# A change to a kernel

A Trainium2 kernel in Tile for eight cores. Each change is traced through the code before it is run; then its result is given, and at the end why.

## The inputs

From the reference program:

~~~python
kernel_name = 'mk_seq_preln_d1_jaxref_r4_cc7249'
~~~

The reference program's inputs, by name, type and shape, before any split over the cores:

~~~text
L0_attn_x: bfloat16 [16, 512, 256]
L0_attn_Wq: bfloat16 [256, 256]
L0_attn_bq: bfloat16 [256]
L0_attn_Wk: bfloat16 [256, 256]
L0_attn_bk: bfloat16 [256]
L0_attn_Wv: bfloat16 [256, 256]
L0_attn_bv: bfloat16 [256]
L0_attn_Wo: bfloat16 [256, 256]
L0_ffn_router_w: bfloat16 [8, 256]
L0_ffn_router_b: bfloat16 [8]
L0_ffn_temperature: bfloat16 [1]
L0_ffn_wg: bfloat16 [8, 256, 512]
L0_ffn_wp: bfloat16 [8, 256, 512]
L0_ffn_wo: bfloat16 [8, 512, 256]
~~~

## The kernel

This version passes the check below.

~~~python
from concourse import bass, mybir
from concourse.masks import make_identity
from concourse.libnrt import PhysicalAddress, get_dma_mask_from_physical, logical_to_physical_core_id
FP = mybir.dt.float32
BF = mybir.dt.bfloat16
U32 = mybir.dt.uint32
A = mybir.ActivationFunctionType
O = mybir.AluOpType
X = mybir.AxisListType.X
CAP = 192
def input_shard_spec():
    return {"L0_attn_x": (("core_a", "core_b", "hbm"), None, None)}
def kernel(tc, ins, outs):
    nc = tc.nc
    v, s, g_, pe = nc.vector, nc.scalar, nc.gpsimd, nc.tensor
    x = ins["L0_attn_x"]
    out = outs[0]
    ALL = [list(range(8))]
    with tc.sbuf_pool(name="const", bufs=1) as cp, tc.sbuf_pool(name="work", bufs=2) as wp_, \
            tc.psum_pool(name="pm", bufs=2) as pm:
        ES = {mybir.EngineType.PE, mybir.EngineType.Activation, mybir.EngineType.DVE}
        ordered = tc.manual_schedule(engines=ES | {mybir.EngineType.Pool})
        ordered.__enter__()
        early = tc.manual_schedule(engines={mybir.EngineType.SP})
        early.__enter__()
        xs = cp.tile([128, 8, 256], BF, name="xs")
        wn = {}
        for nm in ("k", "q"):
            wn[nm] = cp.tile([128, 2, 256], BF, name="wn" + nm)
        def ldx(eng, c0, n):
            b = c0 // 4
            eng.dma_start(out=xs[:, c0:c0 + n, :], in_=x[b].rearrange("(c p) e -> p c e", p=128)[:, c0 - 4 * b:c0 - 4 * b + n, :])
        def ldw(eng, t, nm):
            eng.dma_start(out=t[:], in_=ins[nm][:, :].rearrange("(c p) e -> p c e", p=128))
        ldx(nc.sync, 0, 2)
        ldx(s, 2, 2)
        ldw(nc.sync, wn["q"], "L0_attn_Wq")
        ldw(s, wn["k"], "L0_attn_Wk")
        wv_n = cp.tile([128, 2, 256], BF, name="wvn")
        bqk = cp.tile([4, 2, 4, 32], BF, name="bqk")
        bv = cp.tile([128, 256], BF, name="bv")
        ident = cp.tile([128, 128], BF, name="ident")
        make_identity(nc, ident[:])
        halfc = cp.tile([128, 4], FP, name="halfc")
        g_.memset(halfc[:], -0.5)
        v.memset(bqk[:], 0.0)
        for k, nm in enumerate(("q", "k")):
            nc.sync.dma_start(out=bqk[:, k, :, 0:16], in_=ins["L0_attn_b" + nm][:].rearrange("(g i d) -> g i d", g=4, i=4))
        ldw(nc.sync, wv_n, "L0_attn_Wv")
        warm = cp.tile([128, 4], FP, name="warm")
        s.activation(warm[:], halfc[:], A.Exp)
        nc.sync.dma_start(out=bv[:], in_=ins["L0_attn_bv"][:].partition_broadcast(128))
        ldx(nc.sync, 4, 4)
        wo_n = cp.tile([128, 2, 256], BF, name="won")
        nc.sync.dma_start(out=wo_n[:], in_=ins["L0_attn_Wo"][:, :].rearrange("(c p) e -> p c e", p=128))
        rb = cp.tile([128, 8], BF, name="rb")
        nc.sync.dma_start(out=rb[:], in_=ins["L0_ffn_router_b"][:].partition_broadcast(128))
        tmp = cp.tile([128, 1], BF, name="tmp")
        nc.sync.dma_start(out=tmp[:], in_=ins["L0_ffn_temperature"][:].partition_broadcast(128))
        rw_n = cp.tile([8, 256], BF, name="rwn")
        nc.sync.dma_start(out=rw_n[:], in_=ins["L0_ffn_router_w"][:, :])
        xrT = []
        for b in range(2):
            t = cp.tile([128, 2, 512], BF, name=f"xrT{b}")
            nc.sync.dma_start_transpose(out=t[:], in_=x[b])
            xrT.append(t)
        wg = cp.tile([128, 8, 2, 512], BF, name="wg")
        wpp = cp.tile([128, 8, 2, 512], BF, name="wpp")
        wo = cp.tile([128, 8, 4, 256], BF, name="wo")
        for e in range(8):
            nc.sync.dma_start(out=wg[:, e], in_=ins["L0_ffn_wg"][e].rearrange("(c p) f -> p c f", p=128))
            nc.sync.dma_start(out=wpp[:, e], in_=ins["L0_ffn_wp"][e].rearrange("(c p) f -> p c f", p=128))
            nc.sync.dma_start(out=wo[:, e], in_=ins["L0_ffn_wo"][e].rearrange("(c p) f -> p c f", p=128))
        ind = cp.tile([128, 4], FP, name="ind")
        sel4 = ident[:].rearrange("p (a b) -> p a b", a=4)
        augq = cp.tile([128, 512], BF, name="augq")
        augk = cp.tile([128, 512], BF, name="augk")
        v.memset(augq[:], 0.0)
        wT = {}
        for nm in ("k", "q"):
            wT[nm] = cp.tile([128, 2, 16, 32], BF, name="wT" + nm)
            v.memset(wT[nm][:, :, :, 16:32], 0.0)
        for r in (16, 17, 18):
            v.tensor_reduce(ind[:, r - 16:r - 15], sel4[:, :, r], X, O.add)
        v.tensor_scalar(augk[:], augq[:], ind[:, 2:3], None, O.add)
        v.tensor_copy(augq[:, 0:1], ind[:, 0:1])
        v.tensor_copy(augq[:, 511:512], ind[:, 1:2])
        v.tensor_scalar(augk[:, 511:512], ind[:, 0:1], -4.0e9, ind[:, 2:3], O.mult, O.add)
        v.tensor_scalar(augk[:, 0:1], ind[:, 1:2], -4.0e9, ind[:, 2:3], O.mult, O.add)
        aug = {"q": augq, "k": augk}
        bqkf = {nm: cp.tile([128, 4], FP, name=f"bf{nm}") for nm in ("q", "k")}
        identf = cp.tile([128, 128], FP, name="identf")
        ones = cp.tile([128, 128], FP, name="ones")
        onesb = cp.tile([128, 128], BF, name="onesb")
        io8i = cp.tile([128, 8], mybir.dt.int32, name="io8i")
        io8 = cp.tile([128, 8], FP, name="io8")
        base8 = cp.tile([128, 8], FP, name="base8")
        triu = cp.tile([128, 128], BF, name="triu")
        ioci = cp.tile([128, CAP], mybir.dt.int32, name="ioci")
        ioc = cp.tile([128, CAP], BF, name="ioc")
        def late_consts():
            for b in range(2):
                g_.memset(vA[b][:, :, :, 16:17], 1.0)
            g_.memset(onesb[:], 1.0)
            g_.tensor_copy(identf[:], ident[:])
            g_.memset(ones[:], 1.0)
            g_.iota(io8i[:], pattern=[[1, 8]], base=0, channel_multiplier=0)
            g_.tensor_copy(io8[:], io8i[:])
            g_.tensor_scalar(base8[:], io8[:], float(CAP), None, O.mult)
            g_.memset(triu[:], 1.0)
            g_.affine_select(out=triu[:], in_=triu[:], pattern=[[1, 128]], base=0, channel_multiplier=-1, compare_op=O.is_gt, fill=0.0)
            g_.iota(ioci[:], pattern=[[1, CAP]], base=0, channel_multiplier=0)
            g_.tensor_copy(ioc[:], ioci[:])
        invT = cp.tile([128, 1], FP, name="invT")
        sumrw = cp.tile([128, 8], FP, name="sumrw")
        rwT = cp.tile([128, 2, 8], BF, name="rwT")
        woT = cp.tile([128, 2, 272], BF, name="woT")
        wvT = cp.tile([128, 2, 256], BF, name="wvT")
        def mm(shape, dt=FP, nm="mm"):
            return pm.tile(list(shape), dt, name=nm, tag="mm")
        def prep_qk(nm, eng):
            pt = mm([128, 2, 256], BF)
            for c in range(2):
                for f in range(2):
                    pe.transpose(pt[:, c, 128 * f:128 * f + 128], wn[nm][:, f, 128 * c:128 * c + 128], ident[:])
            src = pt[:].rearrange("p c (h d) -> p c h d", h=16)
            (s.copy if eng is s else v.tensor_copy)(wT[nm][:, :, :, 0:16], src)
        def prep_v():
            pt = mm([128, 2, 256], BF)
            for c in range(2):
                for f in range(2):
                    pe.transpose(pt[:, c, 128 * f:128 * f + 128], wv_n[:, f, 128 * c:128 * c + 128], ident[:])
            v.tensor_copy(wvT[:], pt[:])
        def prep_o():
            pt = mm([128, 2, 256], BF)
            for c in range(2):
                for f in range(2):
                    pe.transpose(pt[:, c, 128 * f:128 * f + 128], wo_n[:, f, 128 * c:128 * c + 128], ident[:])
            v.tensor_copy(woT[:, :, 0:256], pt[:])
            ptr = mm([128, 2, 8], BF)
            for c in range(2):
                pe.transpose(ptr[:, c, :], rw_n[:, 128 * c:128 * c + 128], ident[0:8, 0:8])
            v.tensor_copy(rwT[:], ptr[:])
        def prep_r():
            pM = mm([128, 3, 8])
            for c in range(2):
                for f in range(2):
                    pe.matmul(pM[:, c, :], wo_n[:, f, 128 * c:128 * c + 128], rwT[:, f, :], start=f == 0, stop=f == 1)
            for f in range(2):
                pe.matmul(pM[:, 2, :], onesb[:], rwT[:, f, :], start=f == 0, stop=f == 1)
            mh = wp_.tile([128, 2, 8], FP, name="mh")
            v.tensor_copy(woT[:, :, 256:264], pM[:, 0:2, :])
            v.tensor_copy(mh[:], woT[:, :, 256:264])
            v.tensor_tensor(woT[:, :, 264:272], pM[:, 0:2, :], mh[:], O.subtract)
            v.tensor_copy(sumrw[:], pM[:, 2, :])
            v.tensor_scalar(invT[:], tmp[:], 0.1, None, O.max)
            v.reciprocal(invT[:], invT[:])
        def lnstats(src):
            st = wp_.tile([128, 4, 6], FP, name="st")
            mv = wp_.tile([128, 4, 2], FP, name="mv")
            rs = wp_.tile([128, 4], FP, name="rs")
            for c in range(4):
                v.bn_stats(st[:, c, :], src[:, c, :])
                v.bn_aggr(mv[:, c, :], st[:, c, :])
            g_.tensor_scalar(rs[:], mv[:, :, 1], 1e-5, None, O.add)
            g_.tensor_tensor(rs[:], rs[:], halfc[:], O.pow)
            return mv, rs
        def lnapply(src, dst, mv, rs, eng):
            for c in range(4):
                eng.tensor_scalar(dst[:, c, :], src[:, c, :], mv[:, c, 0:1], rs[:, c:c + 1], O.subtract, O.mult)
        def tr_tok(src, dst, copy):
            pt = mm([128, 2, 512], BF)
            for e in range(2):
                for c in range(4):
                    pe.transpose(pt[:, e, 128 * c:128 * c + 128], src[:, c, 128 * e:128 * e + 128], ident[:])
            copy(dst[:], pt[:])
        ap_cm = tc.sbuf_pool(name="att", bufs=1)
        ap_ = ap_cm.__enter__()
        qT, kT, vA, xT1 = [], [], [], []
        for b in range(2):
            qT.append(ap_.tile([128, 4, 512], BF, name=f"qt{b}"))
            kT.append(ap_.tile([128, 4, 512], BF, name=f"kt{b}"))
            va = ap_.tile([128, 4, 16, 17], BF, name=f"va{b}")
            vA.append(va)
            xT1.append(ap_.tile([128, 2, 512], BF, name=f"xT{b}"))
        def ln1(b, eng):
            xn = ap_.tile([128, 4, 256], BF, name="xn", bufs=1)
            src = xs[:, 4 * b:4 * b + 4]
            lnapply(src, xn, *lnstats(src), eng)
            return xn
        def qk(b, gi, nm, cuts=(0, 512)):
            dst = qT[b] if nm == "q" else kT[b]
            ps = mm([128, 512])
            for c in range(2):
                pe.matmul(ps[:], wT[nm][:, c, 4 * gi:4 * gi + 4, :].rearrange("p a b -> p (a b)"), xT1[b][:, c, :], start=c == 0, stop=c == 1)
            for lo, hi in zip(cuts, cuts[1:]):
                v.scalar_tensor_tensor(dst[:, gi, lo:hi], ps[:, lo:hi], bqkf[nm][:, gi:gi + 1], aug[nm][:, lo:hi], O.add, O.add)
        def vproj(b, t2):
            ps = mm([128, 2, 256])
            for t in range(2):
                for c in range(2):
                    pe.matmul(ps[:, t, :], xT1[b][:, c, 128 * (2 * t2 + t):128 * (2 * t2 + t) + 128], wvT[:, c, :], start=c == 0, stop=c == 1)
            v.tensor_tensor(vA[b][:, 2 * t2:2 * t2 + 2, :, 0:16], ps[:].rearrange("p t (h d) -> p t h d", h=16),
                            bv[:].rearrange("p (h d) -> p h d", h=16).unsqueeze(1).to_broadcast([128, 2, 16, 16]), O.add)
        mine = [cp.tile([128, 1024], BF, name=f"mine{b}") for b in range(2)]
        rcp = cp.tile([128, 2, 4, 2, 8], FP, name="rcp")
        attk = [cp.tile([128, 4, 256], BF, name=f"attk{b}") for b in range(2)]
        def scores(u, pr):
            b, gi, kc = u
            ps = psc.tile([128, 2, 512], FP, name="ps", tag="ps")
            for j in range(2):
                r = 32 * (2 * pr + j)
                pe.matmul(ps[:, j, :], kT[b][r:r + 32, gi, 128 * kc:128 * kc + 128], qT[b][r:r + 32, gi, :],
                          start=True, stop=True, tile_position=(r, 0))
            return ps
        def expo(ps):
            p = ap_.tile([128, 2, 512], BF, name="p", bufs=15)
            s.activation(p[:], ps[:], A.Exp, scale=0.25)
            return p
        po = [None]
        def pv(m, q, pts):
            b, gi, pr, j = m // 4, m % 4, q // 2, q % 2
            if not j:
                po[0] = mm([128, 4, 2, 17])
            o = po[0]
            for t in range(4):
                for k in range(4):
                    pe.matmul(o[:, t, j, :], pts[k][pr][:, j, 128 * t:128 * t + 128], vA[b][:, k, 4 * gi + 2 * pr + j, :],
                              start=k == 0, stop=k == 3)
            if j:
                rc = rcp[:, b, gi, pr, :].rearrange("p (t i) -> p t i", t=4)
                v.reciprocal(rc, o[:, :, :, 16])
                h = 4 * gi + 2 * pr
                v.tensor_tensor(attk[b][:, :, 16 * h:16 * h + 32].rearrange("p t (i d) -> p t i d", i=2), o[:, :, :, 0:16],
                                rc.unsqueeze(3).to_broadcast([128, 4, 2, 16]), O.mult)
        def wt(nm, shape=(128, 4, 8), dt=FP):
            return wp_.tile(list(shape), dt, name=nm)
        def b4(a):
            return a.unsqueeze(2).to_broadcast([128, 4, 8])
        def b8(a):
            return a.unsqueeze(1).to_broadcast([128, 4, 8])
        res = [None, None]
        state = [{}, {}]
        def after(b, tail):
            ev = s.copy if tail else v.tensor_copy
            st = state[b]
            def keep(key, make):
                if key not in st:
                    st[key] = make()
                return st[key]
            def s_att():
                st["aT"] = wp_.tile([128, 2, 512], BF, name="aT", bufs=1)
                tr_tok(attk[b], st["aT"], ev)
                keep("x1", lambda: wp_.tile([128, 4, 256], FP, name="x1"))
                keep("L", lambda: wt("L"))
                keep("st", lambda: wt("st", (128, 4, 6)))
                keep("mv", lambda: wt("mv", (128, 4, 2)))
                keep("rs", lambda: wt("rs", (128, 4)))
                keep("xn", lambda: wp_.tile([128, 4, 256], BF, name="xn2"))
            def s_wo(ts):
                def go():
                    for t in ts:
                        ps = (tm if tail else mm)([128, 272])
                        for c in range(2):
                            pe.matmul(ps[:], st["aT"][:, c, 128 * t:128 * t + 128], woT[:, c, :], start=c == 0, stop=False)
                        for c in range(2):
                            pe.matmul(ps[:, 256:264], xrT[b][:, c, 128 * t:128 * t + 128], rwT[:, c, :], start=False, stop=c == 1 and not tail)
                        if tail:
                            pe.matmul(ps[:, 0:256], ident[:], xs[:, 4 * b + t, :], start=False, stop=True)
                            s.copy(st["x1"][:, t, :], ps[:, 0:256])
                        else:
                            v.tensor_tensor(st["x1"][:, t, :], ps[:, 0:256], xs[:, 4 * b + t, :], O.add)
                        v.tensor_reduce(st["L"][:, t, :], ps[:, 256:272].rearrange("p (a e) -> p e a", a=2), X, O.add)
                        v.bn_stats(st["st"][:, t, :], ps[:, 0:256] if tail else st["x1"][:, t, :])
                        v.bn_aggr(st["mv"][:, t, :], st["st"][:, t, :])
                return go
            def s_ln():
                mv, rs, L = st["mv"], st["rs"], st["L"]
                g_.tensor_scalar(rs[:], mv[:, :, 1], 1e-5, None, O.add)
                g_.tensor_tensor(rs[:], rs[:], halfc[:], O.pow)
                t1 = wt("t1")
                v.tensor_tensor(t1[:], b4(mv[:, :, 0]), b8(sumrw[:]), O.mult)
                v.tensor_tensor(L[:], L[:], t1[:], O.subtract)
                v.tensor_tensor(L[:], L[:], b4(rs[:]), O.mult)
                v.tensor_tensor(L[:], L[:], b8(rb[:]), O.add)
                rm = wt("rm", (128, 4))
                v.tensor_reduce(rm[:], L[:], X, O.max)
                v.tensor_tensor(L[:], L[:], b4(rm[:]), O.subtract)
                lnapply(st["x1"], st["xn"], mv, rs, g_)
                g_.tensor_tensor(st["x1"][:], st["x1"][:], st["xn"][:], O.add)
            def s_c1():
                pt = mm([8, 4, 128])
                for t in range(4):
                    pe.transpose(pt[:, t, :], st["L"][:, t, :], identf[:])
                keep("cm", lambda: wt("cm", (8, 1)))
                v.tensor_reduce(st["cm"][:], pt[:].rearrange("p a b -> p (a b)"), X, O.max)
            def s_c2():
                pcm = mm([128, 8])
                pe.matmul(pcm[:], st["cm"][:].to_broadcast([8, 128]), identf[0:8, 0:8], start=True, stop=True)
                L = st["L"]
                v.tensor_tensor(L[:], L[:], b8(pcm[:]), O.subtract)
                keep("K", lambda: wt("K"))
                s.activation(st["K"][:], L[:], A.Exp, scale=invT[:])
                keep("r", lambda: wt("rsk", (128, 4)))
                keep("c", lambda: wt("csk", (128, 8)))
                keep("G", lambda: wt("G"))
                keep("R", lambda: wt("R", dt=BF))
                v.tensor_reduce(st["r"][:], st["K"][:], X, O.add)
                v.reciprocal(st["r"][:], st["r"][:])
                v.tensor_tensor(st["R"][:], st["K"][:], b4(st["r"][:]), O.mult)
            def s_it(it):
                def go():
                    K, r, c, G = st["K"], st["r"], st["c"], st["G"]
                    pc = mm([128, 8])
                    for t in range(4):
                        pe.matmul(pc[:], onesb[:], st["R"][:, t, :], start=t == 0, stop=t == 3)
                    v.reciprocal(c[:], pc[:])
                    v.tensor_tensor(G[:], K[:], b8(c[:]), O.mult)
                    if it < 2:
                        v.tensor_reduce(r[:], G[:], X, O.add)
                        v.reciprocal(r[:], r[:])
                        v.tensor_tensor(st["R"][:], K[:], b4(r[:]), O.mult)
                    else:
                        s_m()
                return go
            def s_m():
                r, G = st["r"], st["G"]
                v.tensor_tensor(G[:], G[:], b4(r[:]), O.mult)
                m8 = keep("m8", lambda: wt("m8"))
                ix = wt("ix", dt=U32)
                for t in range(4):
                    v.max(m8[:, t, :], G[:, t, :])
                for t in range(4):
                    v.max_index(ix[:, t, :], m8[:, t, :], G[:, t, :])
                ixf = wt("ixf", (128, 4, 2))
                v.tensor_copy(ixf[:], ix[:, :, 0:2])
                o1 = keep("o1", lambda: wt("o1"))
                m = keep("m", lambda: wt("m", dt=BF))
                v.tensor_tensor(o1[:], b8(io8[:]), b4(ixf[:, :, 0]), O.is_equal)
                v.tensor_tensor(m[:], b8(io8[:]), b4(ixf[:, :, 1]), O.is_equal)
                v.tensor_tensor(m[:], o1[:], m[:], O.add)
                keep("oh", lambda: [wp_.tile([128, 4, 2, CAP], BF, name=f"oh{k}") for k in range(4)])
            def s_top():
                G, m, m8 = st["G"], st["m"], st["m8"]
                pr = mm([128, 4, 8])
                pe.matmul(pr[:], triu[:], m[:], start=True, stop=False)
                for d in range(1, 4):
                    pe.matmul(pr[:, d:4, :], onesb[:], m[:, 0:4 - d, :], start=False, stop=d == 3)
                rk = keep("rk", lambda: wt("rk"))
                v.scalar_tensor_tensor(rk[:], pr[:], 1.0, m[:], O.add, O.mult)
                v.tensor_scalar(rk[:], rk[:], -1.0, None, O.add)
                s_oh(0)()
                q = wt("q", (128, 4))
                v.tensor_reduce(q[:], G[:], X, O.add)
                v.tensor_scalar(q[:], q[:], 1e-8, 1e-8, O.add, O.mult)
                v.tensor_tensor(q[:], q[:], m8[:, :, 0], O.add)
                v.tensor_tensor(q[:], q[:], m8[:, :, 1], O.add)
                v.reciprocal(q[:], q[:])
                gk = keep("gk", lambda: wt("gk", (128, 4, 2)))
                v.tensor_tensor(gk[:], m8[:, :, 0:2], q[:].unsqueeze(2).to_broadcast([128, 4, 2]), O.mult)
                gw = keep("gw", lambda: wt("gw", dt=BF))
                v.tensor_tensor(G[:], G[:], m[:], O.mult)
                v.tensor_tensor(gw[:], G[:], b4(q[:]), O.mult)
                keep("idx", lambda: wt("idx", (128, 2, 4), U32))
                keep("ov", lambda: wt("ov"))
                res[b] = (st["xn"], st["x1"], gw, st["oh"], st["idx"], gk)
            def s_rows():
                pos, p1, rk, m, ov = wt("pos"), wt("p1"), st["rk"], st["m"], st["ov"]
                v.tensor_scalar(ov[:], rk[:], float(CAP), None, O.is_ge)
                v.tensor_tensor(pos[:], rk[:], b8(base8[:]), O.add)
                v.scalar_tensor_tensor(pos[:], ov[:], 4096.0, pos[:], O.mult, O.add)
                v.tensor_scalar(pos[:], pos[:], 4.0 * CAP if b else 8.0 * CAP, None, O.min)
                v.tensor_tensor(p1[:], st["o1"][:], pos[:], O.mult)
                v.tensor_tensor(pos[:], m[:], pos[:], O.mult)
                rows = wt("rows", (128, 2, 4))
                v.tensor_reduce(rows[:, 0, :], p1[:], X, O.add)
                v.tensor_reduce(rows[:, 1, :], pos[:], X, O.add)
                v.tensor_tensor(rows[:, 1, :], rows[:, 1, :], rows[:, 0, :], O.subtract)
                v.tensor_copy(st["idx"][:], rows[:])
            def s_oh(k, v=v):
                def go():
                    for e in range(2):
                        for t in range(4):
                            v.tensor_scalar(st["oh"][k][:, t, e, :], ioc[:], st["rk"][:, t, 2 * k + e:2 * k + e + 1], None, O.is_equal)
                return go
            wos = [s_wo(range(4))]
            return [s_att] + wos + [s_ln, s_c1, s_c2] + [s_it(i) for i in range(3)] + [s_top] + ([s_oh(3, g_), s_oh(1), s_oh(2)] if tail else [s_oh(2, g_), s_oh(3, g_), s_oh(1)]) + [s_rows]
        tp_ = ptl = None
        def tm(shape, dt=FP):
            return ptl.tile(list(shape), dt, name="tm", tag="tm") if phase[0] else mm(shape, dt)
        phase = [0]
        def copy(dst, src):
            (s.copy if phase[0] else v.tensor_copy)(dst, src)
        yd = [nc.dram_tensor("yd0", [8 * CAP + 1, 256], BF), nc.dram_tensor("yd1", [4 * CAP + 1, 256], BF)]
        zrow = cp.tile([1, 256], BF, name="zrow")
        v.memset(zrow[:], 0.0)
        for b in range(2):
            nc.sync.dma_start(out=yd[b][(8 - 4 * b) * CAP:(8 - 4 * b) * CAP + 1, :], in_=zrow[:])
        class Sparse:
            def __init__(self, b):
                self.b = b
                self.xg, self.H, self.PO = {}, {}, {}
                self.xn, self.acc, self.gw, self.oh, self.idx, self.gk = res[b]
                self.ohf = [o[:].rearrange("p t e s -> p t (e s)") for o in self.oh]
            def gather(self, e):
                pgt = tm([128, 2, CAP])
                for d in range(2):
                    for t in range(4):
                        pe.matmul(pgt[:, d, :], self.xn[:, t, 128 * d:128 * d + 128], self.oh[e // 2][:, t, e % 2, :], start=t == 0, stop=t == 3)
                xg = cp.tile([128, 2, CAP], BF, name="xg", bufs=6)
                self.xg[e] = xg
                return lambda: copy(xg[:], pgt[:])
            def gates(self):
                self.gs = tp_.tile([128, 12, 2], FP, name="gs")
                self.ohT = tp_.tile([128, 12, 512], BF, name="ohT")
                gsp = mm([128, 12, 2])
                for T in range(6, 12):
                    k = T // 3
                    for t in range(4):
                        pe.matmul(gsp[:, T, :], self.ohf[k][:, t, 128 * (T % 3):128 * (T % 3) + 128], self.gw[:, t, 2 * k:2 * k + 2], start=t == 0, stop=t == 3)
                return lambda: v.tensor_copy(self.gs[:, 6:12, :], gsp[:, 6:12, :])
            def gp(self, e, f2):
                if not f2:
                    self.H[e] = cp.tile([128, 4, CAP], BF, name="h", bufs=4)
                if not phase[0]:
                    for f in (2 * f2, 2 * f2 + 1):
                        ps = mm([128, 2, CAP])
                        for k, w in enumerate((wg, wpp)):
                            for c in range(2):
                                pe.matmul(ps[:, k, :], w[:, e, c, 128 * f:128 * f + 128], self.xg[e][:, c, :], start=c == 0, stop=c == 1)
                        rg = cp.tile([128, 2, CAP], BF, name="rg", bufs=3)
                        v.tensor_scalar(rg[:, 0, :], ps[:, 0, :], 0.0, None, O.max)
                        v.tensor_tensor(self.H[e][:, f, :], ps[:, 1, :], rg[:, 0, :], O.mult)
                    return None
                pg = tm([128, 2, CAP])
                pp = tm([128, 2, CAP])
                for w, dst in ((wg, pg), (wpp, pp)):
                    for f in range(2):
                        for c in range(2):
                            pe.matmul(dst[:, f, :], w[:, e, c, 128 * (2 * f2 + f):128 * (2 * f2 + f) + 128], self.xg[e][:, c, :], start=c == 0, stop=c == 1)
                def ev():
                    rg = cp.tile([128, 2, CAP], BF, name="rg", bufs=3)
                    s.activation(rg[:], pg[:], A.Relu)
                    v.tensor_tensor(self.H[e][:, 2 * f2:2 * f2 + 2, :], pp[:], rg[:], O.mult)
                return ev
            def trans(self, ep, half):
                tiles = (3 * ep + 1, 3 * ep + 2) if half else (3 * ep,)
                pT = mm([128, len(tiles), 512], BF)
                for k, T in enumerate(tiles):
                    for t in range(4):
                        pe.transpose(pT[:, k, 128 * t:128 * t + 128], self.ohf[ep][:, t, 128 * (T % 3):128 * (T % 3) + 128], ident[:])
                return lambda: v.tensor_copy(self.ohT[:, tiles[0]:tiles[-1] + 1, :], pT[:])
            def yy(self, ep):
                if not ep:
                    self.Y = (tp_ if self.b else cp).tile([128, 12, 256], BF, name=f"Y{self.b}")
                y0, y1, y2 = tm([128, 256]), tm([128, 256]), tm([128, 256])
                H0, H1 = self.H[2 * ep], self.H[2 * ep + 1]
                for f in range(4):
                    pe.matmul(y0[:], H0[:, f, 0:128], wo[:, 2 * ep, f, :], start=f == 0, stop=f == 3)
                for f in range(4):
                    pe.matmul(y1[0:64, :], H0[:, f, 128:192], wo[:, 2 * ep, f, :], start=f == 0, stop=f == 3, tile_position=(0, 0))
                    pe.matmul(y1[64:128, :], H1[:, f, 0:64], wo[:, 2 * ep + 1, f, :], start=f == 0, stop=f == 3, tile_position=(0, 64))
                for f in range(4):
                    pe.matmul(y2[:], H1[:, f, 64:192], wo[:, 2 * ep + 1, f, :], start=f == 0, stop=f == 3)
                def ev():
                    T, Y = 3 * ep, self.Y
                    if not self.b or ep < 2:
                        for k, y in enumerate((y0, y1, y2)):
                            s.copy(Y[:, T + k, :], y[:])
                        nc.sync.dma_start(out=yd[self.b][128 * T:128 * T + 384, :].rearrange("(k p) d -> p k d", p=128), in_=Y[:, T:T + 3, :])
                        return
                    gs = self.gs
                    s.mul(Y[:, T, :], y0[:], gs[:, T, 0:1])
                    s.mul(Y[0:64, T + 1, :], y1[0:64, :], gs[0:64, T + 1, 0:1])
                    s.mul(Y[64:128, T + 1, :], y1[64:128, :], gs[64:128, T + 1, 1:2])
                    s.mul(Y[:, T + 2, :], y2[:], gs[:, T + 2, 1:2])
                return ev
            def out(self, t):
                return mine[self.b][:, 256 * t:256 * t + 256]
            def comb(self, t, last):
                if not last:
                    self.PO[t] = tm([128, 256])
                po = self.PO[t]
                for T in range(9, 12) if last else range(6, 9):
                    pe.matmul(po[:], self.ohT[:, T, 128 * t:128 * t + 128], self.Y[:, T, :], start=T == 6, stop=T == 11)
                if not last:
                    return None
                return lambda: v.tensor_tensor(self.out(t), po[:], self.acc[:, t, :], O.add)
            def fetch(self):
                self.yg = tp_.tile([128, 2, 4, 256], BF, name="yg", bufs=2)
                for t in range(4):
                    for k in range(2):
                        g_.indirect_dma_start(out=self.yg[:, k, t, :], out_offset=None, in_=yd[self.b][:, :],
                                              in_offset=bass.IndirectOffsetOnAxis(ap=self.idx[:, k, t:t + 1], axis=0))
            def mix(self, t):
                acc, gk = self.acc[:, t, :], self.gk
                v.scalar_tensor_tensor(acc, self.yg[:, 0, t, :], gk[:, t, 0:1], acc, O.mult, O.add)
                v.scalar_tensor_tensor(acc if self.b else self.out(t), self.yg[:, 1, t, :], gk[:, t, 1:2], acc, O.mult, O.add)
        def run(seq):
            ev = None
            for f in seq:
                nev = f()
                if ev:
                    ev()
                ev = nev
                yield
            if ev:
                ev()
        def pieces_a(S):
            seq = [lambda: S.gather(0), lambda: S.gather(1)]
            for ep in range(4):
                for e in (2 * ep, 2 * ep + 1):
                    seq += [lambda e=e: S.gp(e, 0), lambda e=e: S.gp(e, 1)]
                    if e + 2 < 8:
                        seq.append(lambda e=e: S.gather(e + 2))
                    if e == 2 * ep and ep:
                        seq.append(lambda ep=ep: S.yy(ep - 1))
            return run(seq + [lambda: None, lambda: S.yy(3)])
        def pieces_b(S, Sa):
            seq = [lambda: S.gather(0), lambda: S.gather(1)]
            for ep in range(4):
                for e in (2 * ep, 2 * ep + 1):
                    seq += [lambda e=e: S.gp(e, 0), lambda e=e: S.gp(e, 1)]
                    if e == 2 * ep and ep:
                        seq.append(lambda ep=ep: S.yy(ep - 1))
                    if e == 5:
                        seq.append(S.fetch)
                    if e + 2 < 8:
                        seq.append(lambda e=e: S.gather(e + 2))
                    if e in (4, 5):
                        seq += [lambda e=e: Sa.mix(2 * e - 8), lambda e=e: Sa.mix(2 * e - 7)]
                    if e == 3:
                        seq.append(S.gates)
                    if ep > 1:
                        seq.append(lambda ep=ep, e=e: S.trans(ep, e % 2))
            seq.append(lambda: S.yy(3))
            for t in range(4):
                seq += [lambda t=t: S.comb(t, 0), lambda t=t: S.mix(t), lambda t=t: S.comb(t, 1)]
            return run(seq)
        I32 = mybir.dt.int32
        flags = cp.tile([1, 4], I32, name="flags")
        def s_flags():
            fl = wt("fl", (128, 4))
            r2 = rcp[:].rearrange("p a b c d -> p (a b c d)")
            v.tensor_reduce(fl[:, 0:1], r2, X, O.max)
            v.tensor_reduce(fl[:, 3:4], r2, X, O.min)
            v.tensor_scalar(fl[:, 0:1], fl[:, 0:1], 1e30, None, O.is_gt)
            v.tensor_scalar(fl[:, 3:4], fl[:, 3:4], 1e-30, None, O.is_lt)
            v.tensor_tensor(fl[:, 0:1], fl[:, 0:1], fl[:, 3:4], O.add)
            for b in range(2):
                v.tensor_reduce(fl[:, 1 + b:2 + b], state[b]["ov"][:].rearrange("p a b -> p (a b)"), X, O.max)
            v.tensor_reduce(fl[:, 3:4], fl[:, 0:3], X, O.add)
            ps = mm([1, 4])
            pe.matmul(ps[:], ones[:, 0:1], fl[:], start=True, stop=True)
            v.tensor_copy(flags[:], ps[:])
        ALLE = [mybir.EngineType.PE, mybir.EngineType.Activation, mybir.EngineType.DVE, mybir.EngineType.Pool]
        def flag(ap, engines=ALLE):
            return nc.values_load(ap, engines=engines, min_val=0, max_val=1 << 16)
        def dense(b, e, fb, xT, gov):
            h = fb.tile([128, 4, 512], BF, name="fh")
            for f in range(4):
                pg, pp = tm([128, 512]), tm([128, 512])
                for w, dst in ((wg, pg), (wpp, pp)):
                    for c in range(2):
                        pe.matmul(dst[:], w[:, e, c, 128 * f:128 * f + 128], xT[:, c, :], start=c == 0, stop=c == 1)
                r = fb.tile([128, 512], BF, name="fr")
                s.activation(r[:], pg[:], A.Relu)
                v.tensor_tensor(h[:, f, :], pp[:], r[:], O.mult)
            acc = res[b][1]
            for t in range(4):
                y = tm([128, 256])
                for f in range(4):
                    pe.matmul(y[:], h[:, f, 128 * t:128 * t + 128], wo[:, e, f, :], start=f == 0, stop=f == 3)
                v.scalar_tensor_tensor(acc[:, t, :], y[:], gov[:, t, e:e + 1], acc[:, t, :], O.mult, O.add)
        def mend_overflow(b, fb):
            st = state[b]
            xT = fb.tile([128, 2, 512], BF, name="fxT")
            tr_tok(st["xn"], xT, v.tensor_copy)
            gov = fb.tile([128, 4, 8], FP, name="fgov")
            v.tensor_tensor(gov[:], st["gw"][:], st["ov"][:], O.mult)
            cnt = fb.tile([1, 8], I32, name="fcnt")
            ps = mm([1, 8])
            for t in range(4):
                pe.matmul(ps[:], ones[:, 0:1], st["ov"][:, t, :], start=t == 0, stop=t == 3)
            v.tensor_copy(cnt[:], ps[:])
            for e in range(8):
                with tc.If(flag(cnt[0:1, e:e + 1]) > 0):
                    dense(b, e, fb, xT, gov)
        def check_and_mend():
            with tc.If(flag(flags[0:1, 3:4]) > 0):
                with tc.sbuf_pool(name="fb", bufs=1) as fb:
                    for b in range(2):
                        with tc.If(flag(flags[0:1, 1 + b:2 + b]) > 0):
                            mend_overflow(b, fb)
        def prelude():
            xn = ap_.tile([128, 4, 256], BF, name="xn", bufs=1)
            st = wp_.tile([128, 4, 6], FP, name="st0")
            mv = wp_.tile([128, 4, 2], FP, name="mv0")
            rs = wp_.tile([128, 4], FP, name="rs0")
            nb = wp_.tile([128, 4], FP, name="nb0")
            for hf in range(2):
                for c in (2 * hf, 2 * hf + 1):
                    v.bn_stats(st[:, c, :], xs[:, c, :])
                for c in (2 * hf, 2 * hf + 1):
                    v.bn_aggr(mv[:, c, :], st[:, c, :])
                h2 = slice(2 * hf, 2 * hf + 2)
                g_.tensor_scalar(rs[:, h2], mv[:, h2, 1], 1e-5, None, O.add)
                g_.tensor_tensor(rs[:, h2], rs[:, h2], halfc[:, 0:2], O.pow)
            late_consts()
            prep_qk("q", s)
            prep_qk("k", s)
            pb = mm([128, 2, 4], BF)
            for k in range(2):
                pe.transpose(pb[:, k, :], bqk[:, k].rearrange("g i d -> g (i d)"), ident[0:4, 0:4])
            pt = mm([128, 2, 512], BF)
            for hf in range(2):
                h2 = slice(2 * hf, 2 * hf + 2)
                c = 2 * hf
                v.scalar_tensor_tensor(nb[:, h2], mv[:, h2, 0], -1.0, rs[:, h2], O.mult, O.mult)
                v.tensor_scalar(xn[:, c, :], xs[:, c, :], mv[:, c, 0:1], rs[:, c:c + 1], O.subtract, O.mult)
                c += 1
                s.activation(xn[:, c, :], xs[:, c, :], A.Identity, bias=nb[:, c:c + 1], scale=rs[:, c:c + 1])
                for c in (2 * hf, 2 * hf + 1):
                    for e in range(2):
                        pe.transpose(pt[:, e, 128 * c:128 * c + 128], xn[:, c, 128 * e:128 * e + 128], ident[:])
                if not hf:
                    for k, nm in enumerate(("q", "k")):
                        v.tensor_copy(bqkf[nm][:], pb[:, k, :])
            v.tensor_copy(xT1[0][:, 0, :], pt[:, 0, :])
            s.copy(xT1[0][:, 1, :], pt[:, 1, :])
            prep_v()
            qk(0, 0, "q")
            qk(0, 0, "k", (0, 128, 512))
        prelude()
        early.__exit__(None, None, None)
        units = [(b, gi, kc) for b in range(2) for gi in range(4) for kc in range(4)]
        bg = {}
        def at(n, f):
            bg.setdefault(n, []).append(f)
        xnb = []
        jobs = [lambda: qk(0, 1, "q"), lambda: qk(0, 1, "k"), lambda: vproj(0, 0), lambda: vproj(0, 1),
                lambda: qk(0, 2, "q"), lambda: qk(0, 2, "k"), lambda: tr_tok(xnb[0], xT1[1], v.tensor_copy),
                lambda: qk(0, 3, "q"), lambda: qk(0, 3, "k"), prep_o, prep_r, lambda: vproj(1, 0), lambda: vproj(1, 1)]
        for gi in range(4):
            jobs += [lambda gi=gi: qk(1, gi, "q"), lambda gi=gi: qk(1, gi, "k")]
        slot = [0, 1, 2, 3, 4, 5, 6, 7, 8, 9, 9, 10, 10, 11, 12, 13, 14, 15, 16, 17, 18]
        for n, f in zip(slot, jobs):
            at(n, f)
        at(1, lambda: xnb.append(ln1(1, g_)))
        SA = []
        for n, f in zip((18, 19, 20, 22, 23, 24, 25, 26, 27, 27, 27, 28, 29), after(0, False)):
            at(n, f)
        pa = []
        def start_a():
            SA.append(Sparse(0))
            pa.append(pieces_a(SA[0]))
        at(27, start_a)
        for n in range(30, 32):
            at(n, lambda: next(pa[0]))
        psc_cm = tc.psum_pool(name="psc", bufs=3)
        psc = psc_cm.__enter__()
        pend = [scores(units[0], 0), scores(units[0], 1)]
        pts = {}
        for n, u in enumerate(units):
            ps = [expo(pend[0]), expo(pend[1])]
            pts.setdefault(n // 4, []).append(ps)
            if n + 1 < len(units):
                pend = [scores(units[n + 1], 0), scores(units[n + 1], 1)]
            if n >= 4:
                m, q = n // 4 - 1, n % 4
                for q in ((2 * q, 2 * q + 1) if q < 2 else ()) if m == 3 else (q,):
                    pv(m, q, pts[m])
            for f in bg.get(n, []):
                f()
        for q in range(4):
            pv(7, q, pts[7])
        phase[0] = 1
        psc_cm.__exit__(None, None, None)
        ap_cm.__exit__(None, None, None)
        pt_cm = tc.psum_pool(name="ptl", bufs=6, reuse_waits="tile")
        ptl = pt_cm.__enter__()
        def send_all():
            with tc.collective(replica_groups=ALL, shared_outs=[e[:] for e in every], sems=8) as cc:
                for arm in tc.SwitchCoreId([mybir.EngineType.Pool, mybir.EngineType.SP], n=256):
                    first = arm.logical - arm.logical % 8
                    phys = [logical_to_physical_core_id(first + r, arm.node_id_4, trn_type="TRN2") for r in range(8)]
                    masks = [get_dma_mask_from_physical(p, phys[0]) for p in phys]
                    me = arm.logical % 8
                    to = PhysicalAddress.from_phys(phys[0])
                    for k in range(8):
                        cc.remote_dma(every[k][:, me, :], mine[k // 4][:, 256 * (k % 4):256 * (k % 4) + 256], remote_sem=cc.sems[k],
                                      pid=to.pnc, routing_id=to.rid, dma_engine_mask=masks[me])
                    if me == 0:
                        for k in range(8):
                            cc.wait_inc(cc.sems[k], sum(bin(m).count("1") for m in masks), acquire=[every[k][:]])
                        for k in range(8):
                            nc.sync.dma_start(out=out.rearrange("(r b) (t p) d -> b t p r d", b=2, p=128)[k // 4, k % 4], in_=every[k][:])
        gen = pa[0]
        next(gen)
        for f, k in zip(after(1, True) + [s_flags], (2, 1, 5, 1, 2, 2, 2, 3, 1, 1, 1, 1, 1, 1)):
            f()
            for _ in range(k):
                next(gen, None)
        for _ in gen:
            pass
        check_and_mend()
        tp_cm = tc.sbuf_pool(name="tail", bufs=1, reuse_waits="tile")
        tp_ = tp_cm.__enter__()
        every = [tp_.tile([128, 8, 256], BF, name=f"every{k}") for k in range(8)]
        SA[0].fetch()
        for _ in pieces_b(Sparse(1), SA[0]):
            pass
        ordered.__exit__(None, None, None)
        send_all()
        pt_cm.__exit__(None, None, None)
        tp_cm.__exit__(None, None, None)
~~~

## The check

Each version is built for the chip and then run in the instruction-level simulator with its race detector on. The run must end, and the outputs must be finite and agree with the reference within bounds. A version can fail by a data race, a semaphore race, a deadlock, NaN or inf, wrong values, a read of memory that it has not written, or a refusal by the build. The simulator fills memory that was never written with NaN and refuses most reads of bytes that still belong to an earlier tile. Tile gives a tile its slot at its first write; tiles of one tag take their slots in the order in which the code first writes them, while other ready work may be reordered; a deadlock over slots is found when the kernel is built.

## Change 1, to the kernel above

~~~diff
--- before.py
+++ after.py
@@ -156,9 +156,9 @@
             v.tensor_scalar(invT[:], tmp[:], 0.1, None, O.max)
             v.reciprocal(invT[:], invT[:])
         def lnstats(src):
-            st = wp_.tile([128, 4, 6], FP, name="st")
-            mv = wp_.tile([128, 4, 2], FP, name="mv")
-            rs = wp_.tile([128, 4], FP, name="rs")
+            st = wp_.tile([128, 4, 6], FP, name="st1")
+            mv = wp_.tile([128, 4, 2], FP, name="mv1")
+            rs = wp_.tile([128, 4], FP, name="rs1")
             for c in range(4):
                 v.bn_stats(st[:, c, :], src[:, c, :])
                 v.bn_aggr(mv[:, c, :], st[:, c, :])
@@ -188,19 +188,21 @@
             src = xs[:, 4 * b:4 * b + 4]
             lnapply(src, xn, *lnstats(src), eng)
             return xn
-        def qk(b, gi, nm, cuts=(0, 512)):
-            dst = qT[b] if nm == "q" else kT[b]
+        def qk(b, gi, nm, cuts=(0, 512), dst=None, xT=None):
+            dst = (qT[b] if nm == "q" else kT[b])[:, gi, :] if dst is None else dst[:]
+            xT = xT or xT1[b]
             ps = mm([128, 512])
             for c in range(2):
-                pe.matmul(ps[:], wT[nm][:, c, 4 * gi:4 * gi + 4, :].rearrange("p a b -> p (a b)"), xT1[b][:, c, :], start=c == 0, stop=c == 1)
+                pe.matmul(ps[:], wT[nm][:, c, 4 * gi:4 * gi + 4, :].rearrange("p a b -> p (a b)"), xT[:, c, :], start=c == 0, stop=c == 1)
             for lo, hi in zip(cuts, cuts[1:]):
-                v.scalar_tensor_tensor(dst[:, gi, lo:hi], ps[:, lo:hi], bqkf[nm][:, gi:gi + 1], aug[nm][:, lo:hi], O.add, O.add)
-        def vproj(b, t2):
+                v.scalar_tensor_tensor(dst[:, lo:hi], ps[:, lo:hi], bqkf[nm][:, gi:gi + 1], aug[nm][:, lo:hi], O.add, O.add)
+        def vproj(b, t2, dst=None, xT=None):
+            dst, xT = dst or vA[b], xT or xT1[b]
             ps = mm([128, 2, 256])
             for t in range(2):
                 for c in range(2):
-                    pe.matmul(ps[:, t, :], xT1[b][:, c, 128 * (2 * t2 + t):128 * (2 * t2 + t) + 128], wvT[:, c, :], start=c == 0, stop=c == 1)
-            v.tensor_tensor(vA[b][:, 2 * t2:2 * t2 + 2, :, 0:16], ps[:].rearrange("p t (h d) -> p t h d", h=16),
+                    pe.matmul(ps[:, t, :], xT[:, c, 128 * (2 * t2 + t):128 * (2 * t2 + t) + 128], wvT[:, c, :], start=c == 0, stop=c == 1)
+            v.tensor_tensor(dst[:, 2 * t2:2 * t2 + 2, :, 0:16], ps[:].rearrange("p t (h d) -> p t h d", h=16),
                             bv[:].rearrange("p (h d) -> p h d", h=16).unsqueeze(1).to_broadcast([128, 2, 16, 16]), O.add)
         mine = [cp.tile([128, 1024], BF, name=f"mine{b}") for b in range(2)]
         rcp = cp.tile([128, 2, 4, 2, 8], FP, name="rcp")
@@ -241,6 +243,7 @@
             return a.unsqueeze(1).to_broadcast([128, 4, 8])
         res = [None, None]
         state = [{}, {}]
+        fl = cp.tile([128, 4], FP, name="fl")
         def after(b, tail):
             ev = s.copy if tail else v.tensor_copy
             st = state[b]
@@ -341,7 +344,7 @@
                 v.tensor_tensor(m[:], o1[:], m[:], O.add)
                 keep("oh", lambda: [wp_.tile([128, 4, 2, CAP], BF, name=f"oh{k}") for k in range(4)])
             def s_top():
-                G, m, m8 = st["G"], st["m"], st["m8"]
+                m = st["m"]
                 pr = mm([128, 4, 8])
                 pe.matmul(pr[:], triu[:], m[:], start=True, stop=False)
                 for d in range(1, 4):
@@ -349,7 +352,11 @@
                 rk = keep("rk", lambda: wt("rk"))
                 v.scalar_tensor_tensor(rk[:], pr[:], 1.0, m[:], O.add, O.mult)
                 v.tensor_scalar(rk[:], rk[:], -1.0, None, O.add)
-                s_oh(0)()
+                v.tensor_reduce(fl[:, 1 + b:2 + b], rk[:].rearrange("p a b -> p (a b)"), X, O.max)
+                if b:
+                    v.tensor_scalar(fl[:, 1:3], fl[:, 1:3], float(CAP), None, O.is_ge)
+            def s_gates():
+                G, m, m8 = st["G"], st["m"], st["m8"]
                 q = wt("q", (128, 4))
                 v.tensor_reduce(q[:], G[:], X, O.add)
                 v.tensor_scalar(q[:], q[:], 1e-8, 1e-8, O.add, O.mult)
@@ -384,7 +391,8 @@
                             v.tensor_scalar(st["oh"][k][:, t, e, :], ioc[:], st["rk"][:, t, 2 * k + e:2 * k + e + 1], None, O.is_equal)
                 return go
             wos = [s_wo(range(4))]
-            return [s_att] + wos + [s_ln, s_c1, s_c2] + [s_it(i) for i in range(3)] + [s_top] + ([s_oh(3, g_), s_oh(1), s_oh(2)] if tail else [s_oh(2, g_), s_oh(3, g_), s_oh(1)]) + [s_rows]
+            return [s_att] + wos + [s_ln, s_c1, s_c2] + [s_it(i) for i in range(3)] + [s_top] + ([s_oh(0), s_gates, s_oh(3, g_), s_oh(1), s_oh(2)] if tail else
+                    [s_oh(0), s_gates, s_oh(2, g_), s_oh(3, g_), s_oh(1)]) + [s_rows]
         tp_ = ptl = None
         def tm(shape, dt=FP):
             return ptl.tile(list(shape), dt, name="tm", tag="tm") if phase[0] else mm(shape, dt)
@@ -539,23 +547,23 @@
             return run(seq)
         I32 = mybir.dt.int32
         flags = cp.tile([1, 4], I32, name="flags")
-        def s_flags():
-            fl = wt("fl", (128, 4))
+        def s_range():
             r2 = rcp[:].rearrange("p a b c d -> p (a b c d)")
             v.tensor_reduce(fl[:, 0:1], r2, X, O.max)
             v.tensor_reduce(fl[:, 3:4], r2, X, O.min)
-            v.tensor_scalar(fl[:, 0:1], fl[:, 0:1], 1e30, None, O.is_gt)
+            v.tensor_scalar(fl[:, 0:1], fl[:, 0:1], 1e-30, None, O.is_gt)
             v.tensor_scalar(fl[:, 3:4], fl[:, 3:4], 1e-30, None, O.is_lt)
             v.tensor_tensor(fl[:, 0:1], fl[:, 0:1], fl[:, 3:4], O.add)
-            for b in range(2):
-                v.tensor_reduce(fl[:, 1 + b:2 + b], state[b]["ov"][:].rearrange("p a b -> p (a b)"), X, O.max)
-            v.tensor_reduce(fl[:, 3:4], fl[:, 0:3], X, O.add)
-            ps = mm([1, 4])
-            pe.matmul(ps[:], ones[:, 0:1], fl[:], start=True, stop=True)
-            v.tensor_copy(flags[:], ps[:])
-        ALLE = [mybir.EngineType.PE, mybir.EngineType.Activation, mybir.EngineType.DVE, mybir.EngineType.Pool]
+            v.memset(fl[:, 3:4], 0.0)
+        def s_flags():
+            ps = mm([1, 8])
+            pe.matmul(ps[:, 0:4], ones[:, 0:1], fl[:], start=True, stop=True)
+            v.tensor_copy(flags[:], ps[:, 0:4])
+            v.tensor_tensor(flags[:, 3:4], flags[:, 0:1], flags[:, 1:2], O.max)
+            v.tensor_tensor(flags[:, 3:4], flags[:, 3:4], flags[:, 2:3], O.max)
+        ALLE = [mybir.EngineType.PE, mybir.EngineType.Activation, mybir.EngineType.DVE, mybir.EngineType.Pool, mybir.EngineType.SP]
         def flag(ap, engines=ALLE):
-            return nc.values_load(ap, engines=engines, min_val=0, max_val=1 << 16)
+            return nc.values_load(ap, engines=engines)
         def dense(b, e, fb, xT, gov):
             h = fb.tile([128, 4, 512], BF, name="fh")
             for f in range(4):
@@ -574,11 +582,11 @@
                 v.scalar_tensor_tensor(acc[:, t, :], y[:], gov[:, t, e:e + 1], acc[:, t, :], O.mult, O.add)
         def mend_overflow(b, fb):
             st = state[b]
-            xT = fb.tile([128, 2, 512], BF, name="fxT")
+            xT = fb.tile([128, 2, 512], BF, name=f"fxT{b}")
             tr_tok(st["xn"], xT, v.tensor_copy)
-            gov = fb.tile([128, 4, 8], FP, name="fgov")
+            gov = fb.tile([128, 4, 8], FP, name=f"fgov{b}")
             v.tensor_tensor(gov[:], st["gw"][:], st["ov"][:], O.mult)
-            cnt = fb.tile([1, 8], I32, name="fcnt")
+            cnt = fb.tile([1, 8], I32, name=f"fcnt{b}")
             ps = mm([1, 8])
             for t in range(4):
                 pe.matmul(ps[:], ones[:, 0:1], st["ov"][:, t, :], start=t == 0, stop=t == 3)
@@ -586,9 +594,49 @@
             for e in range(8):
                 with tc.If(flag(cnt[0:1, e:e + 1]) > 0):
                     dense(b, e, fb, xT, gov)
+        def mend_softmax(fb):
+            q1, k1 = fb.tile([128, 512], BF, name="fq"), fb.tile([128, 512], BF, name="fk")
+            va, xT = fb.tile([128, 4, 16, 17], BF, name="fva"), fb.tile([128, 2, 512], BF, name="fxT")
+            p, pT = fb.tile([128, 512], BF, name="fp"), fb.tile([128, 4, 128], BF, name="fpT")
+            mx, rc, xn = fb.tile([128, 1], FP, name="fmx"), fb.tile([128, 1], FP, name="frc"), fb.tile([128, 4, 256], BF, name="fxn")
+            v.memset(va[:, :, :, 16:17], 1.0)
+            for b in range(2):
+                src = xs[:, 4 * b:4 * b + 4]
+                lnapply(src, xn, *lnstats(src), v)
+                tr_tok(xn, xT, v.tensor_copy)
+                for t2 in range(2):
+                    vproj(b, t2, va, xT)
+                for gi in range(4):
+                    qk(b, gi, "q", dst=q1, xT=xT)
+                    qk(b, gi, "k", dst=k1, xT=xT)
+                    for i in range(4):
+                        h, r = 4 * gi + i, 32 * i
+                        for t in range(4):
+                            sc = tm([128, 512])
+                            pe.matmul(sc[:], q1[r:r + 32, 128 * t:128 * t + 128], k1[r:r + 32, :], start=True, stop=True, tile_position=(r, 0))
+                            v.tensor_reduce(mx[:], sc[:], X, O.max)
+                            v.tensor_scalar(mx[:], mx[:], -0.25, None, O.mult)
+                            s.activation(p[:], sc[:], A.Exp, scale=0.25, bias=mx[:])
+                            pt = mm([128, 4, 128], BF)
+                            for k in range(4):
+                                pe.transpose(pt[:, k, :], p[:, 128 * k:128 * k + 128], ident[:])
+                            v.tensor_copy(pT[:], pt[:])
+                            o = mm([128, 17])
+                            for k in range(4):
+                                pe.matmul(o[:], pT[:, k, :], va[:, k, h, :], start=k == 0, stop=k == 3)
+                            v.reciprocal(rc[:], o[:, 16:17])
+                            v.tensor_scalar(attk[b][:, t, 16 * h:16 * h + 16], o[:, 0:16], rc[:], None, O.mult)
+            for b in range(2):
+                for f in after(b, True):
+                    f()
+            for _ in pieces_a(SA[0]):
+                pass
+            s_flags()
         def check_and_mend():
             with tc.If(flag(flags[0:1, 3:4]) > 0):
                 with tc.sbuf_pool(name="fb", bufs=1) as fb:
+                    with tc.If(flag(flags[0:1, 0:1]) > 0):
+                        mend_softmax(fb)
                     for b in range(2):
                         with tc.If(flag(flags[0:1, 1 + b:2 + b]) > 0):
                             mend_overflow(b, fb)
@@ -648,7 +696,7 @@
             at(n, f)
         at(1, lambda: xnb.append(ln1(1, g_)))
         SA = []
-        for n, f in zip((18, 19, 20, 22, 23, 24, 25, 26, 27, 27, 27, 28, 29), after(0, False)):
+        for n, f in zip((18, 19, 20, 22, 23, 24, 25, 26, 27, 27, 27, 27, 27, 28, 29), after(0, False)):
             at(n, f)
         pa = []
         def start_a():
@@ -697,7 +745,10 @@
                             nc.sync.dma_start(out=out.rearrange("(r b) (t p) d -> b t p r d", b=2, p=128)[k // 4, k % 4], in_=every[k][:])
         gen = pa[0]
         next(gen)
-        for f, k in zip(after(1, True) + [s_flags], (2, 1, 5, 1, 2, 2, 2, 3, 1, 1, 1, 1, 1, 1)):
+        chain = after(1, True)
+        chain.insert(3, s_range)
+        chain.insert(11, s_flags)
+        for f, k in zip(chain, (2, 1, 0, 5, 1, 2, 2, 2, 3, 2, 1, 0, 1, 0, 1, 1, 1)):
             f()
             for _ in range(k):
                 next(gen, None)
~~~

### Trace

1. The hunks, in order.
 - `lnstats`: names `st/mv/rs` become `st1/mv1/rs1` in `wp_` (bufs=2).
 - `qk`, `vproj`: optional `dst` and `xT`.
 - `fl` moves from `wt` to the bufs=1 pool `cp`, [128,4] fp32.
 - `s_top` writes `fl[:, 1+b]` from `rk`; its `s_oh(0)` becomes a list entry and its rest becomes `s_gates`.
 - The return list of `after` grows from 13 to 15 entries.
 - `s_flags` splits into `s_range` and `s_flags`. A 1e30 threshold becomes 1e-30.
 - `ALLE` gains SP, and `flag` drops its bounds.
 - `fxT/fgov/fcnt` get a batch suffix.
 - New `mend_softmax`, called under a nested If.
 - Slots for batch 0 and the tail chain are relisted.

2. Which branch runs? `v.tensor_scalar(fl[:, 0:1], fl[:, 0:1], 1e-30, None, O.is_gt)` acts on the maximum of reciprocals of softmax sums. Sums of at most 512 moderate exponentials give reciprocals far above 1e-30, so the column is 1 on every partition. The minimum test gives 0, the sum is 1, and the matmul with `ones` gives 128. `flags[0]` is 128 and `flags[3]` is at least 128. The mend branch therefore always runs, and the verdict depends on it being correct.

3. Schedule counts. Batch 0 has s_att, wo, ln, c1, c2, three its, top, oh0, gates, oh2, oh3, oh1, rows: 15, against 15 slots. `s_gates` is at 27 and sets `res[0]`; `at(27, start_a)` is appended later, so `Sparse(0)` finds it. For the tail, 15 plus two inserts is 17, and k has 17 entries. `chain.insert(3, s_range)` moves s_top to index 9 and oh0 to 10, so `s_flags` at 11 follows s_top. Closed.

4. Are all columns of `fl` written before the matmul? Column 1 is written by batch 0's s_top. Columns 0 and 3 come from `s_range`, with 3 ending in `v.memset(fl[:, 3:4], 0.0)`. Column 2 comes from batch 1's s_top, which then thresholds `fl[:, 1:3]` once. All reads follow writes on DVE with Tile's dependencies. In the mend, after(0) rewrites column 1 raw and after(1) writes column 2 and thresholds again, so no stale 0/1 is compared with 192. `rk` is -1 where unselected, so a maximum of at least 192 is exactly overflow, matching `ov`.

5. Can the replay of `after` block on slots? Each long-lived tile goes through `keep`: x1, L, st, mv, rs, xn, cm, K, r, c, G, R, m8, o1, m, oh, rk, gk, gw, idx, ov. Two batches hold both slots of each tag, and the replay writes the same objects. `aT` has bufs=1 and is made anew, but the old one's last reader is s_wo, already issued. t1, rm, ix, ixf, q, pos, p1 and rows are short-lived. `lnstats` would have needed a third "st" while both were held; the name `st1` separates it, and its three users roll over two slots. No wait cycle.

6. Does the replay of `pieces_a(SA[0])` see the fresh data? `SA[0]` holds xn, acc, oh, idx and gk, the same kept objects. Its `Y0` is a new tile under a bufs=1 tag; the first one's last reader is the store into `yd[0]`, issued earlier. xg (6), h (4) and rg (3) roll. In phase 1, PSUM is `tm` with 6 banks; the greatest overlap is yy's 3 plus gp's 2, so 5. The second store into `yd[0]` and the later `fetch` are the same kind of DRAM dependency as the first. SP must take the branch too, which the SP in `ALLE` provides.

7. x1 is accumulated in place by `g_.tensor_tensor(st["x1"][:], st["x1"][:], st["xn"][:], O.add)`: is the residual doubled? No: s_wo with tail=True overwrites x1 by `s.copy(st["x1"][:, t, :], ps[:, 0:256])` first. `mix` comes only after the mend, and `dense` adds only in mend_overflow after the softmax mend.

8. The attention rerun, b=0, gi=0, i=0, t=0. `q1`, `k1` are [128,512] bf16; `dst[:]` is sliced lo=0, hi=512. sc is [128 queries, 512 keys] fp32, one 2 KiB bank, contracted over rows 0-31 at `tile_position=(0, 0)`. DVE takes the row maximum, scales by -0.25, and ACT computes exp(0.25·sc + mx), at most 1. Four transposes give [keys, queries] in 1 KiB of PSUM. `pT[:, k, :]` against `va[:, k, h, :]` gives [128,17], with column 16 the sum. A middle trip, gi=1, i=2, t=1, has r=64, h=6 and columns 96:112 of `attk`. The last, gi=3, i=3, t=3, has r=96, h=15 and columns 240:256. Layouts agree with `pv`, which also writes chunk t, head h. The same aug rows carry the mask, -1e9 after scaling, which exp takes to 0. A maximum element contributes 1, so the reciprocal is finite.

9. Unwritten reads in the rerun? `va` ones column: memset on DVE; 0:16 by vproj for both t2. xn, xT, q1, k1 are fully written each trip. bqkf, aug, wT, wvT, bv, xs, xrT lie in `cp`, not in the closed `att` pool. `qT[b]` and `xT1[b]` are not touched when arguments are given, since `xT or xT1[b]` short-circuits on an object; whether a tile has a truth value is not printed.

10. Operands. DVE reads PSUM with one PSUM input in each of `tensor_reduce`, `tensor_scalar` and `scalar_tensor_tensor`; GpSimd gets only SBUF tiles in lnstats and lnapply. The Trainium skill's PSUM page warns of engines meeting in one bank; DVE and ACT both read sc, but ACT needs mx, which follows the DVE read. The different row groups r write fresh `tm` banks, whose reuse waits on their readers. int32 `max` on flags handles small counts exactly.

11. Space. fb gains q1, k1, va, xT, p, pT and xn, about 10 KiB plus small tiles, after `att` (p alone 30 KiB) is closed and before `tail` opens. The growth is safe. Whether `values_load` has default bounds is not printed.

12. The altered threshold forces the mend every time, but the mend recomputes the same outputs in a stable form, with kept tiles and all engines branching. The riskiest access is the replayed writes to kept state, closed by `if key not in st`. What remains is the builder's handling of slots inside an If and the unbounded load. A pass is the forecast.

Verdict before the run: it passes the check (chance of passing: 68 in 100).

### Result

The version passed the check.

## Why change 1 passed

A near version deadlocked:

~~~text
concourse.bass_interp.DeadlockException: Deadlock detected!
Tile st_2170 (needed by I-2173, InstBNStats from kernel.py::163) is waiting for a slot of tag 'st' (without tag= or offset=, a tile's tag is its name) of pool 'work' (bufs=2); all of that tag's slots are held by st_1573, st_928.
If the tiles on a line above must be live at the same time, raise bufs= for their tag or give some of them another tag.
Core 0, ins I-2174, InstBNStatsAggregate from kernel.py::164 deadlocked waiting for instruction I-2173, InstBNStats from kernel.py::163 to complete in instruction I-2174
[cut]
~~~

From that version to this one:

~~~diff
--- before.py
+++ after.py
@@ -157,7 +157,7 @@
             v.reciprocal(invT[:], invT[:])
         def lnstats(src):
-            st = wp_.tile([128, 4, 6], FP, name="st")
-            mv = wp_.tile([128, 4, 2], FP, name="mv")
-            rs = wp_.tile([128, 4], FP, name="rs")
+            st = wp_.tile([128, 4, 6], FP, name="st1")
+            mv = wp_.tile([128, 4, 2], FP, name="mv1")
+            rs = wp_.tile([128, 4], FP, name="rs1")
             for c in range(4):
                 v.bn_stats(st[:, c, :], src[:, c, :])
@@ -562,5 +562,5 @@
             v.tensor_tensor(flags[:, 3:4], flags[:, 0:1], flags[:, 1:2], O.max)
             v.tensor_tensor(flags[:, 3:4], flags[:, 3:4], flags[:, 2:3], O.max)
-        ALLE = [mybir.EngineType.PE, mybir.EngineType.Activation, mybir.EngineType.DVE, mybir.EngineType.Pool]
+        ALLE = [mybir.EngineType.PE, mybir.EngineType.Activation, mybir.EngineType.DVE, mybir.EngineType.Pool, mybir.EngineType.SP]
         def flag(ap, engines=ALLE):
             return nc.values_load(ap, engines=engines)
~~~

The change holds where the rebuilt softmax meets the kept tiles. `mend_softmax` calls `lnstats` after both batches have run `after`, and then replays `after(b, True)` for both. Through `keep("st", lambda: wt("st", (128, 4, 6)))` each batch keeps one `st`, and the replayed `s_wo` writes it again in `v.bn_stats(st["st"][:, t, :], ...)`. So neither tile can be released before the `lnstats` of the mend, which comes earlier in the code.

`work` has bufs=2. In the near version `lnstats` also used the name `st`, so its request was for a third slot. The message says so: st_2170, needed by I-2173 (`InstBNStats`), waits for tag 'st', whose slots are held by st_1573 and st_928. These are the two kept tiles: the only other earlier `st` is that of `ln1(1, g_)`, which nothing touches after its own `lnstats`. `mv` and `rs` had the same name clash. The rule is in the message: without `tag=` or `offset=`, a tile's tag is its name, and a tag has only bufs slots.

`name="st1"`, `name="mv1"` and `name="rs1"` give `lnstats` its own slots, and no later code rewrites those tiles, so they roll over. The other line that differs adds SP to `ALLE`, for the stores that `yy` issues from `nc.sync` inside the branch; the printed message reports no fault there. The branch does run: 1e-30 lies below any plausible reciprocal here, so this pass exercises the mend.

On a chip. No chip run of this version is shown, and a pass in the simulator leaves that open.

The trace in hindsight. The forecast was right. Step 5 decided it: it saw that two batches hold both `st` slots and that `st1` separates the third request, which is what the near version's message shows. Step 12 names `if key not in st` as the closing line; that line keeps both tiles alive, and the rename that step 5 found is the other half. Step 11 falls short: the batch suffix also gives `mend_overflow` two tiles `fxT0` and `fxT1` beside the `fxT` of `mend_softmax`, where there was one, so `fb` grows by 2 KiB per partition more than the tiles it lists, and by a second `fgov` and `fcnt`; the pass shows that the space sufficed. Recounted and matching: 15 entries against 15 slots, 17 chain entries against 17 counts, three users of `lnstats`, 5 of 6 `tm` banks, and 10368 bytes per partition for the seven tiles that step 11 names. The pass settles the doubts left open in steps 9, 11 and 12: the truth value of a tile in `dst or vA[b]`, the unbounded `values_load`, and slots inside an If. Those had rested on lines not printed.

To carry over. When a change calls a helper again after other code has kept tiles of the same name that are still to be rewritten, count the live tiles of that tag against bufs, because without `tag=` or `offset=` a tile's tag is its name.
